# Rescheduling the tail of the graph pipeline: banks and order of the last aggregation, spread of VectorE work over the steps, a split input-load semaphore, and finer waits in the second linear layer

A Trainium2 kernel in raw Bass, reviewed for correctness before it was run.

## The reference

~~~python
import numpy as np
import jax
import jax.numpy as jnp
def _softmax(x, axis=-1):
    return jax.nn.softmax(x, axis=axis)
def _gelu(x):
    return jax.nn.gelu(x, approximate=True)
def _silu(x):
    return jax.nn.silu(x)
def _sigmoid(x):
    return jax.nn.sigmoid(x)
def _layernorm(x, axis=-1, eps=1e-05):
    m = jnp.mean(x, axis=axis, keepdims=True)
    v = jnp.var(x, axis=axis, keepdims=True)
    return (x - m) / jnp.sqrt(v + eps)
def _scatter_add(tgt, idx, src, axis=0):
    return tgt.at[idx].add(src)
def _segment_sum(src, seg, n):
    return jax.ops.segment_sum(src, seg, n)
kernel_name = 'mk_adj_preln_d2_adj_r2_5af60e'
def setup_inputs(seed: int=0):
    np.random.seed(seed)
    _w = jnp.asarray
    def _rec_inputs():
        import jax
        import jax.numpy as jnp
        _gk = jax.random.key(seed)
        x = -0.000125 + 0.9999 * jax.random.normal(jax.random.fold_in(_gk, 1), (8, 1024, 128), jnp.float32)
        _a = jax.random.bernoulli(jax.random.fold_in(_gk, 2), 0.0078125, (1024, 1024))
        _a = jnp.logical_or(_a, jnp.swapaxes(_a, -1, -2))
        _a = jnp.logical_or(_a, jnp.eye(1024, dtype=bool))
        _af = _a.astype(jnp.float32)
        _af = _af * jax.random.uniform(jax.random.fold_in(_gk, 3), (1024, 1024), jnp.float32, 0.05, 0.000488281)
        adj = _af
        return (x, adj)
    x, adj = _rec_inputs()
    def _L0_gnn_setup():
        import jax, jax.numpy as jnp
        import numpy as np
        B, T, D, H = (64, 1024, 128, 128)
        MAX_SKIP = 4
        def _lstm_last(Wih, Whh, bih, bhh, xs):
            N, _, Hd = xs.shape
            bias = bih + bhh
            def step(carry, x_t):
                h, c = carry
                g = x_t @ Wih.T + h @ Whh.T + bias
                i, f, gg, o = jnp.split(g, 4, axis=-1)
                c = jax.nn.sigmoid(f) * c + jax.nn.sigmoid(i) * jnp.tanh(gg)
                h = jax.nn.sigmoid(o) * jnp.tanh(c)
                return ((h, c), None)
            init = (jnp.zeros((N, Hd), xs.dtype), jnp.zeros((N, Hd), xs.dtype))
            (h_last, _), _ = jax.lax.scan(step, init, jnp.swapaxes(xs, 0, 1))
            return h_last
        key = jax.random.key(seed)
        ks = jax.random.split(key, 8)
        s = 0.05
        x = jax.random.normal(ks[0], (B, T, D), jnp.float32)
        adj = jax.random.uniform(ks[1], (T, T), jnp.float32) / T
        Wg0 = jax.random.normal(ks[2], (D, H), jnp.float32) * s
        bg0 = jnp.zeros((H,), jnp.float32)
        Wg1 = jax.random.normal(ks[3], (H, H), jnp.float32) * s
        bg1 = jnp.zeros((H,), jnp.float32)
        Wih = jax.random.normal(ks[4], (MAX_SKIP, 4 * H, H), jnp.float32) * s
        Whh = jax.random.normal(ks[5], (MAX_SKIP, 4 * H, H), jnp.float32) * s
        bih = jax.random.normal(ks[6], (MAX_SKIP, 4 * H), jnp.float32) * s
        bhh = jax.random.normal(ks[7], (MAX_SKIP, 4 * H), jnp.float32) * s
        return dict(x=x, adj=adj, Wg0=Wg0, bg0=bg0, Wg1=Wg1, bg1=bg1, Wih=Wih, Whh=Whh, bih=bih, bhh=bhh)
    _L0_gnn_all = _L0_gnn_setup()
    _L0_gnn_in = {k: v for k, v in _L0_gnn_all.items() if k in ('Wg0', 'bg0', 'Wg1', 'bg1', 'Wih', 'Whh', 'bih', 'bhh')}
    del _L0_gnn_all
    def _L1_gnn_setup():
        import jax, jax.numpy as jnp
        import numpy as np
        EPS = 1e-05
        def _batchnorm(x, gamma, beta):
            mu = jnp.mean(x, axis=0)
            var = jnp.var(x, axis=0)
            return (x - mu) * jax.lax.rsqrt(var + EPS) * gamma + beta
        key = jax.random.key(seed)
        ks = jax.random.split(key, 4)
        b, n, d, h, o = (32, 1024, 128, 256, 128)
        features = jax.random.normal(ks[0], (b, n, d), dtype=jnp.float32)
        A = jax.random.uniform(ks[1], (n, n), dtype=jnp.float32)
        lim1 = float(np.sqrt(6.0 / (d + h)))
        W1 = jax.random.uniform(ks[2], (h, d), minval=-lim1, maxval=lim1, dtype=jnp.float32)
        b1 = jnp.zeros((h,), jnp.float32)
        lim2 = float(np.sqrt(6.0 / (h + o)))
        W2 = jax.random.uniform(ks[3], (o, h), minval=-lim2, maxval=lim2, dtype=jnp.float32)
        b2 = jnp.zeros((o,), jnp.float32)
        g1 = jnp.ones((h,), jnp.float32)
        be1 = jnp.zeros((h,), jnp.float32)
        g2 = jnp.ones((o,), jnp.float32)
        be2 = jnp.zeros((o,), jnp.float32)
        return {'features': features, 'A': A, 'W1': W1, 'b1': b1, 'g1': g1, 'be1': be1, 'W2': W2, 'b2': b2, 'g2': g2, 'be2': be2}
    _L1_gnn_all = _L1_gnn_setup()
    _L1_gnn_in = {k: v for k, v in _L1_gnn_all.items() if k in ('W1', 'b1', 'g1', 'be1', 'W2', 'b2', 'g2', 'be2')}
    del _L1_gnn_all
    return {'x': x, 'adj': adj, 'L0_gnn_Wg0': _L0_gnn_in['Wg0'], 'L0_gnn_bg0': _L0_gnn_in['bg0'], 'L0_gnn_Wg1': _L0_gnn_in['Wg1'], 'L0_gnn_bg1': _L0_gnn_in['bg1'], 'L0_gnn_Wih': _L0_gnn_in['Wih'], 'L0_gnn_Whh': _L0_gnn_in['Whh'], 'L0_gnn_bih': _L0_gnn_in['bih'], 'L0_gnn_bhh': _L0_gnn_in['bhh'], 'L1_gnn_W1': _L1_gnn_in['W1'], 'L1_gnn_b1': _L1_gnn_in['b1'], 'L1_gnn_g1': _L1_gnn_in['g1'], 'L1_gnn_be1': _L1_gnn_in['be1'], 'L1_gnn_W2': _L1_gnn_in['W2'], 'L1_gnn_b2': _L1_gnn_in['b2'], 'L1_gnn_g2': _L1_gnn_in['g2'], 'L1_gnn_be2': _L1_gnn_in['be2']}
def reference(x, adj, L0_gnn_Wg0, L0_gnn_bg0, L0_gnn_Wg1, L0_gnn_bg1, L0_gnn_Wih, L0_gnn_Whh, L0_gnn_bih, L0_gnn_bhh, L1_gnn_W1, L1_gnn_b1, L1_gnn_g1, L1_gnn_be1, L1_gnn_W2, L1_gnn_b2, L1_gnn_g2, L1_gnn_be2):
    import jax
    import jax.numpy as jnp
    def _L0_gnn_ref(x, adj, Wg0, bg0, Wg1, bg1, Wih, Whh, bih, bhh):
        import jax, jax.numpy as jnp
        import numpy as np
        B, T, D, H = (64, 1024, 128, 128)
        MAX_SKIP = 4
        def _lstm_last(Wih, Whh, bih, bhh, xs):
            N, _, Hd = xs.shape
            bias = bih + bhh
            def step(carry, x_t):
                h, c = carry
                g = x_t @ Wih.T + h @ Whh.T + bias
                i, f, gg, o = jnp.split(g, 4, axis=-1)
                c = jax.nn.sigmoid(f) * c + jax.nn.sigmoid(i) * jnp.tanh(gg)
                h = jax.nn.sigmoid(o) * jnp.tanh(c)
                return ((h, c), None)
            init = (jnp.zeros((N, Hd), xs.dtype), jnp.zeros((N, Hd), xs.dtype))
            (h_last, _), _ = jax.lax.scan(step, init, jnp.swapaxes(xs, 0, 1))
            return h_last
        h = jax.nn.relu(jnp.einsum('ts,bsh->bth', adj, x @ Wg0 + bg0))
        h = jax.nn.relu(jnp.einsum('ts,bsh->bth', adj, h @ Wg1 + bg1))
        Bv, Tv, Hd = h.shape
        for p in range(1, MAX_SKIP + 1):
            nw = Tv // p
            wins = h[:, :nw * p, :].reshape(Bv * nw, p, Hd)
            last = _lstm_last(Wih[p - 1], Whh[p - 1], bih[p - 1], bhh[p - 1], wins)
            idx = jnp.arange(nw) * p + (p - 1)
            h = h.at[:, idx, :].set(last.reshape(Bv, nw, Hd))
        return h
    def _L1_gnn_ref(features, A, W1, b1, g1, be1, W2, b2, g2, be2):
        import jax, jax.numpy as jnp
        import numpy as np
        EPS = 1e-05
        def _batchnorm(x, gamma, beta):
            mu = jnp.mean(x, axis=0)
            var = jnp.var(x, axis=0)
            return (x - mu) * jax.lax.rsqrt(var + EPS) * gamma + beta
        b, n, d = features.shape
        A_norm = A + jnp.eye(n, dtype=A.dtype)
        deg = jnp.sum(A_norm, axis=0) + jnp.sum(A_norm, axis=1) - jnp.diagonal(A_norm)
        dinv = jax.lax.rsqrt(deg)
        A_hat = A_norm * dinv[:, None] * dinv[None, :]
        agg = jnp.einsum('nm,bmd->bnd', A_hat, features)
        x = agg.reshape(-1, d)
        h = jax.nn.relu(_batchnorm(x @ W1.T + b1, g1, be1))
        out = h @ W2.T + b2
        out = _batchnorm(out, g2, be2)
        return out.reshape(b, n, -1)
    h = jnp.maximum(_layernorm(x, axis=-1), 0.0)
    x = x + _L0_gnn_ref(h, adj, L0_gnn_Wg0, L0_gnn_bg0, L0_gnn_Wg1, L0_gnn_bg1, L0_gnn_Wih, L0_gnn_Whh, L0_gnn_bih, L0_gnn_bhh)
    h = jnp.maximum(_layernorm(x, axis=-1), 0.0)
    x = x + _L1_gnn_ref(h, adj, L1_gnn_W1, L1_gnn_b1, L1_gnn_g1, L1_gnn_be1, L1_gnn_W2, L1_gnn_b2, L1_gnn_g2, L1_gnn_be2)
    return x
_drawn_inputs = setup_inputs
def setup_inputs(seed=0):
    import zlib
    import numpy as np
    out = dict(_drawn_inputs(seed))
    spreads = {'L0_gnn_bg0': (0.0, 0.8),
     'L0_gnn_bg1': (0.0, 0.8),
     'L1_gnn_b1': (0.0, 0.8),
     'L1_gnn_g1': (1.0, 0.2),
     'L1_gnn_be1': (0.0, 0.1),
     'L1_gnn_b2': (0.0, 0.8),
     'L1_gnn_g2': (1.0, 0.2),
     'L1_gnn_be2': (0.0, 0.1)}
    factors = {'L0_gnn_Wg0': 8.0, 'L0_gnn_Wg1': 8.0, 'L0_gnn_Wih': 6.115, 'L0_gnn_Whh': 8.0}
    for name, (base, spread) in spreads.items():
        noise = np.random.default_rng([zlib.crc32(name.encode()), seed]).standard_normal(out[name].shape)
        drawn = base * np.exp(spread * noise) if base else spread * noise
        out[name] = jnp.asarray(drawn.astype(out[name].dtype))
    for name, factor in factors.items():
        out[name] = (out[name] * factor).astype(out[name].dtype)
    return out
~~~

## The kernel before

This version passed the check below.

Parts that the change does not touch are left out, as marked.

~~~python
from contextlib import ExitStack
import concourse.bass as bass
from concourse import mybir
ALU = mybir.AluOpType
ACT = mybir.ActivationFunctionType
AX = mybir.AxisListType.X
F32 = mybir.dt.float32
F32R = mybir.dt.float32r
P = 128
B, T, D, H = 8, 1024, 128, 128
F = 256
NT = T // P
CH = 512
NC = T // CH
TPC = CH // P
MAX_SKIP = 4
EPS = 1e-5
GATES = 4
IN, FORGET, CELL, OUT = range(GATES)
class Step:
    def __init__(self, p, s, first_column, windows):
        self.p, self.s, self.first_column, self.windows = p, s, first_column, windows
# ... lines 23 to 28 left out
FIRST_CONSTS, CONSTS = 3, 15
EARLY_TILES = 4
BACK_ORDER = list(range(B // 2, B - 1)) + list(range(B // 2))
def even(n):
    return n + n % 2
ALL_TILES = range(NT)
FIRST_TILES, LAST_TILES = range(TPC), range(TPC, NT)
STEPS = [Step(1, 0, c * CH, CH) for c in range(NC)]
for _p in range(2, MAX_SKIP + 1):
    STEPS += [Step(_p, _s, _s, even(T // _p)) for _s in range(_p)]
NS = len(STEPS)
TW = max(even(T // p) * p for p in range(1, MAX_SKIP + 1))
GATE_USES = [(k, g) for k, st in enumerate(STEPS) for g in st.gates]
NG = len(GATE_USES)
RECURRENT = [k for k, st in enumerate(STEPS) if not st.ends_windows]
NR = len(RECURRENT)
RESPLIT = [k for k, st in enumerate(STEPS) if st.ends_windows and st.p < MAX_SKIP]
NX = NC + len(RESPLIT)
# ... lines 47 to 69 left out
def program(nc, x, adj_t, wg0, wg1, bg0, bg1, wih_t, whh_t, bih_t, bhh_t, w1_t, b1_t, g1_t, be1_t,
            w2_t, b2_t, g2_t, be2_t, ident_in, out):
    scratch = nc.dram_tensor("hidden_scratch", [B - 1, 2, P, T], F32, kind="Internal").ap()
    with ExitStack() as ctx:
        def sb(name, shape, dt=F32):
            return ctx.enter_context(nc.sbuf_tensor(name, shape, dt))
        def sem(name):
            return ctx.enter_context(nc.semaphore(name))
# ... lines 78 to 156 left out
        assert at[0] <= nc.sbuf_usable_end, (at[0], nc.sbuf_usable_end)
        adj_stage = [xa[:, n + 1, :, :].rearrange("p a b -> p (a b)") for n in range(NT - 1)] + [h2[:, :]]
        diag_blocks = hb[:, 0:NC, :].rearrange("p c (n d) -> p (c n) d", d=P)
        w1_stage = hb[:, 3, 0:F]
        whh_stage = [whh_first_stage[:, 0:CH], whh_first_stage[:, CH:T], cand[:, :]]
        wih_stage = [cell_tanh[:, :], cell[:, :], rec[:, :], dinv_row[:, 0:CH]]
        ps = [ctx.enter_context(nc.psum_tensor(f"bank{i}", [P, CH], F32)) for i in range(8)]
        gate_ps = ps[0:4]
        acc = ps[4:6]
        small = ps[6:8]
        def hid_bank(n, front):
            return (small + small if front is None else acc + [small[0], gate_ps[FORGET]])[n]
        def turn(g):
            return [gate_ps[FORGET], gate_ps[IN] if g.loop is None and g.base == B - 1 else acc[1]]
        OUT_SLOTS = 2 * NC
        out_slot = [feat[:, 0:CH], feat[:, CH:T], h2[:, 0:CH], h2[:, CH:T]]
        out_ps = acc + small
        z_pairs = z[:, :, :].rearrange("p (a b) t -> p a (b t)", b=2)
        xa_pairs = xa[:, :, :, :].rearrange("p (a b) (c n) d -> p a (b c) n d", b=2, c=NC)
        adj_in = [sem(f"adj_in{n}") for n in range(NT)]
        first_consts_in = sem("first_consts_in")
        consts_in, x_first_in, x_rest_in, wih_in = sem("consts_in"), sem("x_first_in"), sem("x_rest_in"), sem("wih_in")
        consts_set, consts_made = sem("consts_set"), sem("consts_made")
        adj_hi_ready, adj_lo_ready = sem("adj_hi_ready"), sem("adj_lo_ready")
        w_hi_ready, w_lo_ready = sem("w_hi_ready"), sem("w_lo_ready")
        deg_step, rowsum_ps, dinv_diag, dinv_ps, dinv_ready = (
            sem("deg_step"), sem("rowsum_ps"), sem("dinv_diag"), sem("dinv_ps"), sem("dinv_ready"))
        ln_stats, ln_moments, ln_veps, ln_rstd, ln_centred = (
            [sem(f"{name}{which}") for which in range(2)]
            for name in ("ln_stats", "ln_moments", "ln_veps", "ln_rstd", "ln_centred"))
        ln_done = sem("ln_done")
        w1_hi_set, w1_split = sem("w1_hi_set"), sem("w1_split")
        ln_scaled, norm_t, feat0 = sem("ln_scaled"), sem("norm_t"), sem("feat0")
        y_ps, y_summed, y_hi_set, y_lo_set = sem("y_ps"), sem("y_summed"), sem("y_hi_set"), sem("y_lo_set")
# ... lines 191 to 210 left out
        def periods(eng, body):
            def one(j, loop=None):
                def graph(g, last=B - 1):
                    return Graph(g, loop) if loop is not None or 0 <= g <= last else None
                body(coming=graph(j + 1), front=graph(j), lstm=graph(j - 1), ended=graph(j - 2),
# ... lines 216 to 222 left out
        def normalise_head(eng, g, which):
            eng.wait_ge(ln_moments[which], g.count(1, 1))
            eng.tensor_tensor(veps[:, which, :], moments[:, which, :, 1], eps[:, :], ALU.add).then_inc(ln_veps[which], 1)
            if which == 0:
                wait_past(eng, norm_t, g.count(NC, 0))
                wait_past(eng, f_lo_set, g.count(1, -2))
            else:
                wait_past(eng, norm_t, at_most(g.count(NC, 3 * NC), B * NC))
                wait_past(eng, f_lo_set, g.count(1, 0))
            mean = moments[:, which, :, 0].unsqueeze(2).broadcast_to([P, NT, D])
            eng.tensor_tensor(norm[:, :, :], xa[:, g.index, :, :], mean, ALU.subtract).then_inc(ln_centred[which], 1)
        def normalise_tail(eng, g):
            eng.wait_ge(ln_rstd[0], g.count(1, 1))
            eng.wait_ge(ln_centred[0], g.count(1, 1))
            scale = rstd[:, 0, :].unsqueeze(2).broadcast_to([P, NT, D])
            eng.tensor_tensor(norm[:, :, :], norm[:, :, :], scale, ALU.mult).then_inc(ln_done, 1)
        block = ctx.enter_context(nc.Block())
        @block.sync
        def _(sp):
            sp.dma_start(xa[:, 0, :, :], x[0].rearrange("(n p) d -> p n d", p=P)).then_inc(x_first_in, 16)
            for n in range(NT):
                sp.dma_start(adj_stage[n], adj_t[n * P:(n + 1) * P, :]).then_inc(adj_in[n], 16)
            for p in range(MAX_SKIP):
                sp.dma_start(wih_stage[p], wih_t[:, p, :]).then_inc(wih_in, 16)
            for p in range(1, MAX_SKIP):
                sp.dma_start(whh_stage[p - 1], whh_t[:, p, :]).then_inc(wih_in, 16)
            sp.wait_ge(adj_lo_ready, NT)
            sp.wait_ge(deg_step, NT)
            for b in range(1, B):
                sp.dma_start(xa[:, b, :, :], x[b].rearrange("(n p) d -> p n d", p=P)).then_inc(x_rest_in, 16)
            def stage(coming, front, lstm, ended, back, late):
                for g in (back, late if lstm is None else None):
                    for n in range(4 if g is not None else 0):
                        c, m = n // 2, n % 2
                        sp.wait_ge(hid_set, g.count(4, n + 1))
                        sp.dma_start(scratch[g.index, m, :, c * CH:(c + 1) * CH], hb[:, n, :]).then_inc(hid_stored[n], 16)
            periods(sp, stage)
            for b in BACK_ORDER:
                sp.wait_ge(adj_lo_free if b >= B // 2 else agg_done, 1 if b >= B // 2 else NC * B)
                for n in range(4):
                    sp.wait_ge(hid_stored[n], 16 * (B - 1 if b == B - 2 or b < B // 2 else B - 2))
                sp.dma_start(hid[:, b, :, :], scratch[b].rearrange("m p t -> p m t")).then_inc(hid_in[b], 16)
            with sp.Fori(0, B) as b:
                for c in range(NC):
                    sp.wait_ge(y_added, b * NC + c + 1)
                    sp.dma_start(out[b, c * CH:(c + 1) * CH, :].rearrange("(n p) d -> p n d", p=P),
                                 xa[:, b, c * TPC:(c + 1) * TPC, :]).then_inc(y_stored, 16)
            sp.wait_ge(y_stored, 16 * NC * B)
        @block.gpsimd
        def _(pool):
# ... lines 273 to 287 left out
            root(Graph(0), 0)
            def stage(coming, front, lstm, ended, back, late):
                if front is not None and front.loop is None and front.base == 1:
                    pool.wait_ge(deg_step, NT + 5)
                    pool.tensor_tensor(dinv[:, :], deg[:, 2, :], minus_half[:, :], ALU.pow).then_inc(dinv_diag, 1)
                if ended is not None:
                    if ended.loop is None and ended.base == B - 1:
                        for c in range(NC):
                            pool.wait_ge(ln_veps[1], ended.count(1, c + 1))
                            pool.tensor_tensor(rstd[:, 1, c * TPC:(c + 1) * TPC], veps[:, 1, c * TPC:(c + 1) * TPC],
                                               minus_half[:, 0:TPC], ALU.pow).then_inc(ln_rstd[1], 1)
                    else:
                        layernorm(ended, 1)
# ... lines 301 to 307 left out
        def _(act):
# ... lines 309 to 322 left out
            def gates(g, k):
                st = STEPS[k]
                n = st.windows
                for q in st.gates:
                    act.wait_ge(gate_done, g.count(NG, gate_used(k, q)))
                    wait_past(act, h_ready if q == OUT else cell_ready, g.count(NS, k))
                    act.activation(gate[:, q, 0:n], gate_ps[q][:, 0:n], ACT.Tanh if q == CELL else ACT.Sigmoid,
                                   bias=bias[:, (st.p - 1) * GATES + q:(st.p - 1) * GATES + q + 1]).then_inc(gate_read, 1)
                act.wait_ge(cell_ready, g.count(NS, k + 1))
                act.activation(cell_tanh[:, 0:n], cell[:, 0:n], ACT.Tanh).then_inc(tanh_ready, 1)
            def half(buffer, c):
                return buffer[:, c * CH:(c + 1) * CH]
            def first_features(g, c):
                act.wait_ge(norm_t, g.count(NC, c + 1))
                wait_past(act, y_ps, g.count(2 * NC, 0))
                act.activation(half(feat, c), small[c][:, :], ACT.Relu).then_inc(feat0, 1)
            def second_features(g, c):
                act.wait_ge(adj0_done, g.count(NC, c + 1))
                act.activation(half(feat, c), acc[c][:, :], ACT.Relu).then_inc(feat1, 1)
            def last_features(g, c):
                act.wait_ge(adj1_done, g.count(NC, c + 1))
                wait_past(act, state_split, g.count(NX, NC - NX))
                act.activation(half(h2, c), acc[c][:, :], ACT.Relu).then_inc(h2_ready, 1)
            def hidden(g, n, front):
                m = n % 2
                act.wait_ge(hid_ps, g.count(4, n + 1))
# ... lines 349 to 354 left out
                act.activation(hb[:, n, :], hid_bank(n, front)[:, :], ACT.Identity, bias=bn1[:, 0, m:m + 1]).then_inc(hid_set, 1)
            def stage(coming, front, lstm, ended, back, late):
                for k in range(NS):
                    if k == 0 and front is not None:
# ... lines 359 to 411 left out
        def _(dve):
# ... lines 413 to 453 left out
            def degrees():
# ... lines 455 to 458 left out
                for c in range(NC):
                    dve.wait_ge(rowsum_ps, c + 1)
                    dve.tensor_tensor(tiles_of(tiles, c), acc[c][:, :].rearrange("p (n d) -> p n d", d=P), eye,
                                      ALU.mult).then_inc(deg_step, 1)
                dve.wait_ge(deg_step, NT + 3)
                dve.tensor_reduce(rowsum[:, :], tiles, AX, ALU.add).then_inc(deg_step, 1)
# ... lines 465 to 470 left out
            def inverse_roots():
                dve.wait_ge(dinv_diag, 1)
                dve.wait_ge(deg_step, NT + 5)
                dve.tensor_tensor(tiles, ident[:, :].unsqueeze(1).broadcast_to([P, NT, P]),
                                  dinv[:, :].unsqueeze(2).broadcast_to([P, NT, P]), ALU.mult).then_inc(dinv_step, 1)
            def inverse_root_row():
                for c in range(NC):
                    dve.wait_ge(dinv_ps, c + 1)
                    dve.tensor_copy(half(dinv_row, c), acc[c][:, :]).then_inc(dinv_ready, 1)
            def cells(g, k):
                st = STEPS[k]
                n = st.windows
                dve.wait_ge(gate_read, g.count(NG, gate_used(k, CELL)))
                if st.zero_state:
                    dve.tensor_tensor(cell[:, 0:n], gate[:, IN, 0:n], gate[:, CELL, 0:n], ALU.mult).then_inc(cell_ready, 1)
                    return
                nth = RECURRENT.index(k - 1) + 1
                dve.tensor_tensor(cand[:, 0:n], gate[:, IN, 0:n], gate[:, CELL, 0:n], ALU.mult).then_inc(cand_ready, 1)
                dve.wait_ge(gate_read, g.count(NG, gate_used(k, FORGET)))
                dve.tensor_tensor(cell[:, 0:n], cell[:, 0:n], gate[:, FORGET, 0:n], ALU.mult).then_inc(forgot, 1)
                dve.wait_ge(cand_ready, g.count(NR, nth))
                dve.wait_ge(forgot, g.count(NR, nth))
                dve.tensor_tensor(cell[:, 0:n], cell[:, 0:n], cand[:, 0:n], ALU.add).then_inc(cell_ready, 1)
            def states(g, k):
# ... lines 495 to 499 left out
                h = st.columns(state) if st.ends_windows else rec[:, 0:n]
                dve.tensor_tensor(h, gate[:, OUT, 0:n], cell_tanh[:, 0:n], ALU.mult).then_inc(h_ready, 1)
                if k == NS - 1:
                    return
# ... lines 504 to 509 left out
            def first_split(g):
                for c in range(NC):
                    dve.wait_ge(h2_ready, g.count(NC, c + 1))
                    split(half(h2, c), half(state_hi, c), half(state_lo, c), state_hi_set, g.count(NX, c + 1), state_split)
            def source(g, which, c):
                n = which * NC + c + 1
                dve.wait_ge(y_ps, g.count(2 * NC, n))
# ... lines 517 to 519 left out
                dve.tensor_tensor(sums, small[c][:, :].rearrange("p (n d) -> p n d", d=P),
                                  bg[:, which, :].unsqueeze(1).broadcast_to([P, TPC, H]), ALU.add).then_inc(y_summed, 1)
                dve.wait_ge(y_summed, g.count(2 * NC, n))
                wait_past(dve, adj1_done if which == 0 else adj0_done, g.count(NC, 0 if which == 0 else NC))
                split(sums, tiles_of(y_hi, c), tiles_of(y_lo, c), y_hi_set, g.count(2 * NC, n), y_lo_set)
            def residual(g, c):
                dve.wait_ge(state_t, g.count(NC, c + 1))
                dve.tensor_tensor(tiles_of(xa[:, g.index], c), turn(g)[c][:, :].rearrange("p (n d) -> p n d", d=P),
                                  tiles_of(xa[:, g.index], c), ALU.add).then_inc(x1_ready, 1)
            def features(g, tiles, part):
                n = tiles.stop - tiles.start
                dve.wait_ge(ln_rstd[1], g.count(1, part))
                dve.tensor_tensor(scale[:, tiles], rstd[:, 1, tiles], dinv[:, tiles], ALU.mult).then_inc(ln_scaled, 1)
                dve.wait_ge(ln_scaled, g.count(1, part))
                dve.wait_ge(ln_centred[1], g.count(1, part))
                dve.scalar_tensor_tensor(out=norm[:, tiles, :], in0=norm[:, tiles, :], scalar=0.0,
                                         in1=scale[:, tiles].unsqueeze(2).broadcast_to([P, n, D]),
                                         op0=ALU.max, op1=ALU.mult).then_inc(f_scaled, 1)
                dve.wait_ge(f_scaled, g.count(1, part))
                wait_past(dve, agg_done, g.count(NC, 0))
                dve.tensor_copy(f_hi[:, tiles, :], norm[:, tiles, :]).then_inc(f_hi_set, 1)
            def features_lo(g, tiles, part):
                dve.wait_ge(f_hi_set, g.count(1, part))
                dve.tensor_tensor(f_lo[:, tiles, :], norm[:, tiles, :], f_hi[:, tiles, :].bitcast(F32),
                                  ALU.subtract).then_inc(f_lo_set, 1)
            def last_centred(g, c):
                tiles = slice(c * TPC, (c + 1) * TPC)
# ... lines 547 to 557 left out
                dve.tensor_tensor(veps[:, 1, tiles], moments[:, 1, tiles, 1], eps[:, tiles], ALU.add).then_inc(ln_veps[1], 1)
                dve.wait_ge(f_lo_set, g.count(1, 0))
                dve.tensor_tensor(norm[:, tiles, :], xa[:, g.index, tiles, :],
                                  moments[:, 1, tiles, 0].unsqueeze(2).broadcast_to([P, TPC, D]),
                                  ALU.subtract).then_inc(ln_centred[1], 1)
            def last_features(g, late):
                first, second = slice(0, TPC), slice(TPC, NT)
                residual(g, 0)
                last_centred(g, 0)
                residual(g, 1)
                features(g, first, 1)
                last_centred(g, 1)
                scaled_aggregate(late, 1)
                features(g, second, 2)
                features_lo(g, first, 1)
                features_lo(g, second, 2)
            def scaled_aggregate(g, c):
                dve.wait_ge(agg_done, g.count(NC, c + 1))
                wait_past(dve, y_lo_set, at_most(g.count(2 * NC, 6 * NC + c + 1), 2 * NC * B))
                wait_past(dve, agg_split, g.count(NC, c + 1 - NC))
                dve.tensor_tensor(half(unsplit, c), acc[c][:, :], half(dinv_row, c), ALU.mult).then_inc(agg_scaled, 1)
                dve.wait_ge(agg_scaled, g.count(NC, c + 1))
                wait_past(dve, hid_ps, g.count(4, 0))
                split(half(unsplit, c), half(agg_hi, c), half(agg_lo, c), agg_hi_set, g.count(NC, c + 1), agg_split)
            def hidden_stats(g):
                last = g.loop is None and g.base == B - 1
                for n in range(4):
                    c, m = n // 2, n % 2
                    dve.wait_ge(hid_set, g.count(4, n + 1))
                    fence(n)
                    at = g.base * NC + c if g.loop is None else g.loop * NC + (g.base * NC + c)
                    dve.bn_stats(hstats[:, m, at, :], last_hidden(n) if last else hb[:, n, :]).then_inc(hid_stats, 1)
            def split_weights():
                dve.wait_ge(consts_in, 16 * (CONSTS - FIRST_CONSTS))
                split(w1_stage, w1_hi[:, :], w1_lo[:, :], w1_hi_set, 1, w1_split)
                dve.tensor_tensor(bias[:, :], bias_in[:, 0, :], bias_in[:, 1, :], ALU.add).then_inc(consts_made, 1)
                for n, (lo, stage_, hi) in enumerate(
                        [(wih_lo[:, p, :], wih_stage[p], wih_hi[:, p, :]) for p in range(MAX_SKIP)]
                        + [(whh_lo[:, p, :], whh_stage[p], whh_hi[:, p, :]) for p in range(MAX_SKIP - 1)]):
                    dve.wait_ge(w_hi_ready, n + 1)
                    dve.tensor_tensor(lo, stage_, hi.bitcast(F32), ALU.subtract).then_inc(w_lo_ready, 1)
                dve.wait_ge(w_lo_ready, 2 * MAX_SKIP - 1)
            def stage(coming, front, lstm, ended, back, late):
                start = front is not None and front.loop is None and front.base == 0
                second = front is not None and front.loop is None and front.base == 1
                third = front is not None and front.loop is None and front.base == 2
                alone = lstm is None and not start
                for k in range(NS):
                    if lstm is not None:
                        cells(lstm, k)
                    if k == NS - 1 and front is not None:
                        first_split(front)
                    if lstm is not None:
                        states(lstm, k)
                    if k == 1 and ended is not None and not alone:
                        residual(ended, 0)
                        residual(ended, 1)
                    if k == 1 and front is not None:
                        source(front, 0, 0)
                        source(front, 0, 1)
                        if start:
                            split_adjacency(range(EARLY_TILES, NT))
                            diagonal()
                    if k == 2 and back is not None:
                        scaled_aggregate(back, 0)
                    if k == 2 and ended is not None and not alone:
                        ln_moments_of(ended, 1)
                    if k == (3 if front is not None else 4) and back is not None:
                        scaled_aggregate(back, 1)
                    if k == 2 and second:
                        degrees()
                    if k == 4 and second:
                        inverse_roots()
                    if k == 2 and third:
                        inverse_root_row()
                    if k == 4 and start:
                        split_weights()
                    if k == 4 and ended is not None and not alone:
                        features(ended, slice(0, NT), 1)
                        features_lo(ended, slice(0, NT), 1)
                    if k in (5, 6) and front is not None:
                        source(front, 1, k - 5)
                    if k == 9 and back is not None:
                        hidden_stats(back)
                    if k == 7 and coming is not None:
                        if start:
                            dve.wait_ge(x_rest_in, 16 * (B - 1))
                        ln_moments_of(coming, 0)
                    if k == 9 and late is not None and not alone:
                        scaled_aggregate(late, 0)
                if alone:
                    last_features(ended, late)
                    hidden_stats(late)
                    scaled_aggregate(ended, 0)
                    scaled_aggregate(ended, 1)
                    hidden_stats(ended)
            periods(dve, stage)
            def batchnorm(which, all_stats, weights, ready):
                w = len(all_stats)
# ... lines 657 to 661 left out
                dve.wait_ge(bn_rstd, which + 1)
                dve.tensor_tensor(bns[:, 0:w], bnr[:, 0:w], weights[:, 1, :], ALU.mult).then_inc(bn_own, 1)
                dve.wait_ge(bn_own, 3 * which + 2)
                dve.tensor_tensor(bnu[:, 0:w], bnm[:, 0:w, 0], bns[:, 0:w], ALU.mult).then_inc(bn_own, 1)
                dve.wait_ge(bn_own, 3 * which + 3)
                dve.tensor_tensor(bnt[:, 0:w], weights[:, 2, :], bnu[:, 0:w], ALU.subtract).then_inc(ready, 1)
            dve.wait_ge(hid_stats, 4 * B)
            batchnorm(0, [hstats[:, m, :, :].rearrange("p n s -> p (n s)") for m in range(2)], bn1, bn1_ready)
            for n in range(B * NC):
                dve.wait_ge(z_ps, n + 1)
                piece = z[:, ([B - 1] + BACK_ORDER)[n // NC], (n % NC) * CH:(n % NC + 1) * CH]
                dve.tensor_scalar(piece, gate_ps[n % 4][:, :], bn2[:, 0, 0:1], None, ALU.add).then_inc(z_set, 1)
                dve.wait_ge(z_set, n + 1)
                dve.bn_stats(zstats[:, n, :], piece).then_inc(z_stats, 1)
# ... lines 676 to 685 left out
        def _(pe):
            def product(bank, left, right, first=True, last=True):
                (a_hi, a_lo), (b_hi, b_lo) = left, right
                pe.matmul(bank, a_hi, b_hi, start=first, stop=False)
                pe.matmul(bank, a_hi, b_lo, start=False, stop=False)
                return pe.matmul(bank, a_lo, b_hi, start=False, stop=last)
            def step(g, k):
# ... lines 693 to 695 left out
                for q in st.gates:
# ... lines 697 to 704 left out
                    if st.zero_state:
                        last.then_inc(gate_done, 1)
                if not st.zero_state:
                    pe.wait_ge(rec_split, g.count(NR, RECURRENT.index(k - 1) + 1))
                    for q in st.gates:
                        at = slice(q * H, (q + 1) * H)
                        product(gate_ps[q][:, 0:n], (whh_hi[:, st.p - 2, at], whh_lo[:, st.p - 2, at]),
                                (rec_hi[:, 0:n], rec_lo[:, 0:n]), first=False).then_inc(gate_done, 1)
            def transposed(banks, c, tile):
                for i in range(TPC):
# ... lines 715 to 728 left out
                    transposed(turn(g), c, lambda n: state[:, n * P:(n + 1) * P]).then_inc(state_t, 1)
            def linear(g, which, c):
                if which == 0:
                    pe.wait_ge(feat0, g.count(NC, c + 1))
                else:
                    pe.wait_ge(feat1, g.count(NC, c + 1))
                    pe.wait_ge(y_summed, g.count(2 * NC, c + 1))
                for i in range(TPC):
                    n = c * TPC + i
                    last = pe.matmul(small[c][:, i * P:(i + 1) * P], feat[:, n * P:(n + 1) * P], wg[:, which, :],
                                     start=True, stop=True)
                last.then_inc(y_ps, 1)
            def plus_identity(c, n, part):
                if n // TPC == c:
                    i = n % TPC
                    pe.matmul(acc[c][:, i * P:(i + 1) * P], part[:, n, :], ident_r[:, :], start=False, stop=False)
            def aggregate_hi(c, hi, tiles, with_identity=False):
                for n in tiles:
                    pe.matmul(acc[c][:, :], hi[:, n, :], adj_hi[:, n, c * CH:(c + 1) * CH], start=n == 0, stop=False)
                    pe.matmul(acc[c][:, :], hi[:, n, :], adj_lo[:, n, c * CH:(c + 1) * CH], start=False, stop=False)
                    if with_identity:
                        plus_identity(c, n, hi)
            def aggregate_lo(c, lo, tiles, with_identity=False):
                for n in tiles:
                    if with_identity:
                        plus_identity(c, n, lo)
                    last = pe.matmul(acc[c][:, :], lo[:, n, :], adj_hi[:, n, c * CH:(c + 1) * CH], start=False,
                                     stop=n == NT - 1)
                return last
            def bank_free(g, which, c):
                if which == 0:
                    wait_past(pe, agg_scaled, g.count(NC, c + 1 - 3 * NC))
                    wait_past(pe, h2_ready, g.count(NC, c + 1 - NC))
                    if c == 1:
                        wait_past(pe, x1_ready, g.count(NC, c + 1 - 2 * NC))
                else:
                    pe.wait_ge(feat1, g.count(NC, c + 1))
                    wait_past(pe, hid_set, g.count(4, c + 1 - 3 * 4))
            def convolution_hi(g, which, c, tiles=ALL_TILES):
                if 0 in tiles:
                    bank_free(g, which, c)
                for part in range(NC):
                    of_part = [n for n in tiles if n // TPC == part]
                    if of_part:
                        pe.wait_ge(y_hi_set, g.count(2 * NC, which * NC + part + 1))
                        aggregate_hi(c, y_hi, of_part)
            def first_convolution_hi():
                pe.wait_ge(y_hi_set, NC)
                for n in range(NT):
                    pe.wait_ge(adj_lo_ready, n + 1)
                    for c in range(NC):
                        aggregate_hi(c, y_hi, [n])
            def convolution_lo(g, which, c, tiles=ALL_TILES):
                pe.wait_ge(y_lo_set, g.count(2 * NC, which * NC + NC))
                last = aggregate_lo(c, y_lo, tiles)
                if NT - 1 in tiles:
                    last.then_inc(adj0_done if which == 0 else adj1_done, 1)
            def last_aggregate():
                g = Graph(B - 1)
                for c in range(NC):
                    pe.wait_ge(agg_scaled, g.count(NC, c + 1 - NC))
                for half_ in range(NC):
                    pe.wait_ge(f_hi_set, g.count(1, half_ + 1))
                    for n in range(half_ * TPC, (half_ + 1) * TPC):
                        for c in range(NC):
                            last = pe.matmul(acc[c][:, :], f_hi[:, n, :], adj_lo[:, n, c * CH:(c + 1) * CH],
                                             start=n == 0, stop=False)
                last.then_inc(adj_lo_free, 1)
                for c in range(NC):
                    for n in range(NT):
                        pe.matmul(acc[c][:, :], f_hi[:, n, :], adj_hi[:, n, c * CH:(c + 1) * CH], start=False, stop=False)
                        plus_identity(c, n, f_hi)
                    pe.wait_ge(f_lo_set, g.count(1, NC))
                    aggregate_lo(c, f_lo, ALL_TILES, with_identity=True).then_inc(agg_done, 1)
            def normalised_hi(g, c, ended=None, tiles=ALL_TILES):
                if 0 in tiles:
                    pe.wait_ge(f_hi_set, g.count(1, 1))
                    wait_past(pe, h2_ready, at_most(g.count(NC, 2 * NC + c + 1), B * NC))
                    wait_past(pe, agg_scaled, g.count(NC, c + 1 - NC))
                    if c == 1 and ended is not None:
                        pe.wait_ge(x1_ready, ended.count(NC, c + 1))
                aggregate_hi(c, f_hi, tiles, with_identity=True)
            def normalised_lo(g, c):
                pe.wait_ge(f_lo_set, g.count(1, 1))
                aggregate_lo(c, f_lo, ALL_TILES, with_identity=True).then_inc(agg_done, 1)
            def hidden(g, n, front):
                c, m = n // 2, n % 2
                pe.wait_ge(agg_split, g.count(NC, c + 1))
                if front is None:
                    pe.wait_ge(hid_set, g.count(4, n - 1))
                elif n < 2:
                    pe.wait_ge(feat1, front.count(NC, n + 1))
                elif n == 2:
                    pe.wait_ge(y_summed, front.count(2 * NC, NC + 1))
                else:
                    pe.wait_ge(gate_read, g.count(NG, 2 * NG + gate_used(6, FORGET)))
                product(hid_bank(n, front)[:, :], (w1_hi[:, m * P:(m + 1) * P], w1_lo[:, m * P:(m + 1) * P]),
                        (agg_hi[:, c * CH:(c + 1) * CH], agg_lo[:, c * CH:(c + 1) * CH])).then_inc(hid_ps, 1)
            def row_sums(c):
                pe.wait_ge(h2_ready, c + 1)
                for n in range(NT):
                    pe.matmul(acc[c][:, :], ones_r[:, :], adj_hi[:, n, c * CH:(c + 1) * CH], start=n == 0, stop=False)
                    last = pe.matmul(acc[c][:, :], ones_r[:, :], adj_lo[:, n, c * CH:(c + 1) * CH], start=False,
                                     stop=n == NT - 1)
                last.then_inc(rowsum_ps, 1)
            def spread_inverse_roots(c):
                pe.wait_ge(dinv_step, 3)
                pe.wait_ge(h2_ready, NC + c + 1)
                if c == 1:
                    pe.wait_ge(x1_ready, c + 1)
                pe.matmul(acc[c][:, :], ones[:, :], spread[:, c * CH:(c + 1) * CH], start=True, stop=True).then_inc(dinv_ps, 1)
            def stage(coming, front, lstm, ended, back, late):
                start = front is not None and front.loop is None and front.base == 0
                second = front is not None and front.loop is None and front.base == 1
                third = front is not None and front.loop is None and front.base == 2
                for k in range(NS):
# ... lines 845 to 879 left out
                    if k == 5 and front is not None:
                        convolution_lo(front, 0, 1)
                        if start:
                            pe.wait_ge(consts_in, 16 * (CONSTS - FIRST_CONSTS))
                        linear(front, 1, 0)
                    if k == 6 and front is not None:
# ... lines 886 to 902 left out
                        if k == 6:
                            normalised_hi(late, 0, tiles=FIRST_TILES)
                        if k == 7:
                            normalised_hi(late, 0, tiles=LAST_TILES)
                        if k == 8:
                            normalised_lo(late, 0)
                        if k == 9:
                            normalised_hi(late, 1, tiles=FIRST_TILES)
                        if k == 10:
                            normalised_hi(late, 1, tiles=LAST_TILES)
                if late is not None and lstm is None:
                    normalised_lo(late, 1)
                    for n in range(4):
                        hidden(late, n, front)
                    last_aggregate()
                    for n in range(4):
                        hidden(ended, n, front)
                if start:
                    pe.wait_ge(consts_made, 2)
                    pe.wait_ge(w1_split, 1)
                    pe.wait_ge(w_lo_ready, 2 * MAX_SKIP - 1)
            pe.wait_ge(first_consts_in, 16 * FIRST_CONSTS)
            pe.wait_ge(consts_set, 6)
            periods(pe, stage)
            for n in range(B * NC):
                b, c = ([B - 1] + BACK_ORDER)[n // NC], n % NC
                pe.wait_ge(hid_relu, 2 * n + 2 if n < NC else 2 * (n // NC) + 4)
                if n >= 4:
                    pe.wait_ge(z_set, n - 3)
                for m in range(2):
                    last = pe.matmul(gate_ps[n % 4][:, :], w2[:, m, :], hid[:, b, m, c * CH:(c + 1) * CH],
                                     start=m == 0, stop=m == 1)
                last.then_inc(z_ps, 1)
            def output(pair):
                for n in range(OUT_SLOTS):
                    pe.wait_ge(y_set, pair.count(OUT_SLOTS, n + 1))
                    wait_past(pe, y_added, pair.count(OUT_SLOTS, n + 1 - OUT_SLOTS))
                    transposed(out_ps, n, lambda i: out_slot[n][:, i % TPC * P:(i % TPC + 1) * P]).then_inc(y_t, 1)
            output(Graph(0))
            with pe.Fori(0, B // 2 - 1) as i:
                output(Graph(1, i))
def kernel(x, adj, L0_gnn_Wg0, L0_gnn_bg0, L0_gnn_Wg1, L0_gnn_bg1, L0_gnn_Wih, L0_gnn_Whh, L0_gnn_bih, L0_gnn_bhh,
           L1_gnn_W1, L1_gnn_b1, L1_gnn_g1, L1_gnn_be1, L1_gnn_W2, L1_gnn_b2, L1_gnn_g2, L1_gnn_be2):
# ... lines 946 to 960 left out
    for name, a in laid.items():
        a = np.ascontiguousarray(a)
        arrays[f"{name}_dram"] = a
        args[name] = nc.dram_tensor(f"{name}_dram", a.shape, mybir.dt.from_np(a.dtype), kind="ExternalInput").ap()
    out = nc.dram_tensor("out_dram", (B, T, D), F32, kind="ExternalOutput").ap()
# ... lines 966 to 969 left out
~~~

## The change

The change shortens the serial end of the kernel. The last graph's aggregation moves out of the `acc` banks into two gate banks that the finished LSTM no longer needs, so it can start before the previous graph's second half has been evacuated. VectorE work of a period (`source`, `ln_moments_of`, `features`, `features_lo`) is spread over more LSTM steps so that the recurrence is held up less. Graph 1's input gets its own semaphore so that its layernorm need not wait for graphs 2 to 7, and the second linear layer waits for each half of its hidden features separately.

~~~diff
--- before.py
+++ after.py
@@ -165,8 +165,10 @@
         acc = ps[4:6]
         small = ps[6:8]
         def hid_bank(n, front):
             return (small + small if front is None else acc + [small[0], gate_ps[FORGET]])[n]
+        def agg_bank(g, c):
+            return [gate_ps[CELL], gate_ps[OUT]][c] if g.loop is None and g.base == B - 1 else acc[c]
         def turn(g):
             return [gate_ps[FORGET], gate_ps[IN] if g.loop is None and g.base == B - 1 else acc[1]]
         OUT_SLOTS = 2 * NC
         out_slot = [feat[:, 0:CH], feat[:, CH:T], h2[:, 0:CH], h2[:, CH:T]]
@@ -174,9 +176,10 @@
         z_pairs = z[:, :, :].rearrange("p (a b) t -> p a (b t)", b=2)
         xa_pairs = xa[:, :, :, :].rearrange("p (a b) (c n) d -> p a (b c) n d", b=2, c=NC)
         adj_in = [sem(f"adj_in{n}") for n in range(NT)]
         first_consts_in = sem("first_consts_in")
-        consts_in, x_first_in, x_rest_in, wih_in = sem("consts_in"), sem("x_first_in"), sem("x_rest_in"), sem("wih_in")
+        consts_in, wih_in = sem("consts_in"), sem("wih_in")
+        x_first_in, x_second_in, x_rest_in = sem("x_first_in"), sem("x_second_in"), sem("x_rest_in")
         consts_set, consts_made = sem("consts_set"), sem("consts_made")
         adj_hi_ready, adj_lo_ready = sem("adj_hi_ready"), sem("adj_lo_ready")
         w_hi_ready, w_lo_ready = sem("w_hi_ready"), sem("w_lo_ready")
         deg_step, rowsum_ps, dinv_diag, dinv_ps, dinv_ready = (
@@ -248,9 +251,10 @@
                 sp.dma_start(whh_stage[p - 1], whh_t[:, p, :]).then_inc(wih_in, 16)
             sp.wait_ge(adj_lo_ready, NT)
             sp.wait_ge(deg_step, NT)
             for b in range(1, B):
-                sp.dma_start(xa[:, b, :, :], x[b].rearrange("(n p) d -> p n d", p=P)).then_inc(x_rest_in, 16)
+                sp.dma_start(xa[:, b, :, :],
+                             x[b].rearrange("(n p) d -> p n d", p=P)).then_inc(x_second_in if b == 1 else x_rest_in, 16)
             def stage(coming, front, lstm, ended, back, late):
                 for g in (back, late if lstm is None else None):
                     for n in range(4 if g is not None else 0):
                         c, m = n // 2, n % 2
@@ -566,17 +570,17 @@
                 last_centred(g, 0)
                 residual(g, 1)
                 features(g, first, 1)
                 last_centred(g, 1)
+                features(g, second, 2)
                 scaled_aggregate(late, 1)
-                features(g, second, 2)
                 features_lo(g, first, 1)
                 features_lo(g, second, 2)
             def scaled_aggregate(g, c):
                 dve.wait_ge(agg_done, g.count(NC, c + 1))
                 wait_past(dve, y_lo_set, at_most(g.count(2 * NC, 6 * NC + c + 1), 2 * NC * B))
                 wait_past(dve, agg_split, g.count(NC, c + 1 - NC))
-                dve.tensor_tensor(half(unsplit, c), acc[c][:, :], half(dinv_row, c), ALU.mult).then_inc(agg_scaled, 1)
+                dve.tensor_tensor(half(unsplit, c), agg_bank(g, c)[:, :], half(dinv_row, c), ALU.mult).then_inc(agg_scaled, 1)
                 dve.wait_ge(agg_scaled, g.count(NC, c + 1))
                 wait_past(dve, hid_ps, g.count(4, 0))
                 split(half(unsplit, c), half(agg_hi, c), half(agg_lo, c), agg_hi_set, g.count(NC, c + 1), agg_split)
             def hidden_stats(g):
@@ -611,17 +615,16 @@
                         states(lstm, k)
                     if k == 1 and ended is not None and not alone:
                         residual(ended, 0)
                         residual(ended, 1)
-                    if k == 1 and front is not None:
-                        source(front, 0, 0)
-                        source(front, 0, 1)
-                        if start:
+                    if k in (1, 2) and front is not None:
+                        source(front, 0, k - 1)
+                        if start and k == 2:
                             split_adjacency(range(EARLY_TILES, NT))
                             diagonal()
                     if k == 2 and back is not None:
                         scaled_aggregate(back, 0)
-                    if k == 2 and ended is not None and not alone:
+                    if k == 3 and ended is not None and not alone:
                         ln_moments_of(ended, 1)
                     if k == (3 if front is not None else 4) and back is not None:
                         scaled_aggregate(back, 1)
                     if k == 2 and second:
@@ -631,18 +634,21 @@
                     if k == 2 and third:
                         inverse_root_row()
                     if k == 4 and start:
                         split_weights()
-                    if k == 4 and ended is not None and not alone:
+                    if k == (4 if front is not None else 5) and ended is not None and not alone:
                         features(ended, slice(0, NT), 1)
+                    if k == (4 if front is not None else 6) and ended is not None and not alone:
                         features_lo(ended, slice(0, NT), 1)
                     if k in (5, 6) and front is not None:
                         source(front, 1, k - 5)
                     if k == 9 and back is not None:
                         hidden_stats(back)
-                    if k == 7 and coming is not None:
+                    if k == (6 if start else 7) and coming is not None:
                         if start:
-                            dve.wait_ge(x_rest_in, 16 * (B - 1))
+                            dve.wait_ge(x_second_in, 16)
+                        if second:
+                            dve.wait_ge(x_rest_in, 16 * (B - 2))
                         ln_moments_of(coming, 0)
                     if k == 9 and late is not None and not alone:
                         scaled_aggregate(late, 0)
                 if alone:
@@ -737,23 +743,24 @@
                     n = c * TPC + i
                     last = pe.matmul(small[c][:, i * P:(i + 1) * P], feat[:, n * P:(n + 1) * P], wg[:, which, :],
                                      start=True, stop=True)
                 last.then_inc(y_ps, 1)
-            def plus_identity(c, n, part):
+            def plus_identity(bank, c, n, part):
                 if n // TPC == c:
                     i = n % TPC
-                    pe.matmul(acc[c][:, i * P:(i + 1) * P], part[:, n, :], ident_r[:, :], start=False, stop=False)
+                    pe.matmul(bank[:, i * P:(i + 1) * P], part[:, n, :], ident_r[:, :], start=False, stop=False)
             def aggregate_hi(c, hi, tiles, with_identity=False):
                 for n in tiles:
                     pe.matmul(acc[c][:, :], hi[:, n, :], adj_hi[:, n, c * CH:(c + 1) * CH], start=n == 0, stop=False)
                     pe.matmul(acc[c][:, :], hi[:, n, :], adj_lo[:, n, c * CH:(c + 1) * CH], start=False, stop=False)
                     if with_identity:
-                        plus_identity(c, n, hi)
-            def aggregate_lo(c, lo, tiles, with_identity=False):
+                        plus_identity(acc[c], c, n, hi)
+            def aggregate_lo(c, lo, tiles, identity_bank=None):
+                bank = acc[c] if identity_bank is None else identity_bank
                 for n in tiles:
-                    if with_identity:
-                        plus_identity(c, n, lo)
-                    last = pe.matmul(acc[c][:, :], lo[:, n, :], adj_hi[:, n, c * CH:(c + 1) * CH], start=False,
+                    if identity_bank is not None:
+                        plus_identity(bank, c, n, lo)
+                    last = pe.matmul(bank[:, :], lo[:, n, :], adj_hi[:, n, c * CH:(c + 1) * CH], start=False,
                                      stop=n == NT - 1)
                 return last
             def bank_free(g, which, c):
                 if which == 0:
@@ -782,25 +789,20 @@
                 pe.wait_ge(y_lo_set, g.count(2 * NC, which * NC + NC))
                 last = aggregate_lo(c, y_lo, tiles)
                 if NT - 1 in tiles:
                     last.then_inc(adj0_done if which == 0 else adj1_done, 1)
-            def last_aggregate():
-                g = Graph(B - 1)
-                for c in range(NC):
-                    pe.wait_ge(agg_scaled, g.count(NC, c + 1 - NC))
-                for half_ in range(NC):
-                    pe.wait_ge(f_hi_set, g.count(1, half_ + 1))
-                    for n in range(half_ * TPC, (half_ + 1) * TPC):
-                        for c in range(NC):
-                            last = pe.matmul(acc[c][:, :], f_hi[:, n, :], adj_lo[:, n, c * CH:(c + 1) * CH],
-                                             start=n == 0, stop=False)
-                last.then_inc(adj_lo_free, 1)
-                for c in range(NC):
-                    for n in range(NT):
-                        pe.matmul(acc[c][:, :], f_hi[:, n, :], adj_hi[:, n, c * CH:(c + 1) * CH], start=False, stop=False)
-                        plus_identity(c, n, f_hi)
-                    pe.wait_ge(f_lo_set, g.count(1, NC))
-                    aggregate_lo(c, f_lo, ALL_TILES, with_identity=True).then_inc(agg_done, 1)
+            def last_hi(half_tiles, part):
+                pe.wait_ge(f_hi_set, B - 1 + part)
+                for n in half_tiles:
+                    for c in range(NC):
+                        bank = agg_bank(Graph(B - 1), c)
+                        pe.matmul(bank[:, :], f_hi[:, n, :], adj_hi[:, n, c * CH:(c + 1) * CH], start=n == 0, stop=False)
+                        last = pe.matmul(bank[:, :], f_hi[:, n, :], adj_lo[:, n, c * CH:(c + 1) * CH], start=False, stop=False)
+                        plus_identity(bank, c, n, f_hi)
+                return last
+            def last_lo(c):
+                pe.wait_ge(f_lo_set, B - 1 + NC)
+                aggregate_lo(c, f_lo, ALL_TILES, agg_bank(Graph(B - 1), c)).then_inc(agg_done, 1)
             def normalised_hi(g, c, ended=None, tiles=ALL_TILES):
                 if 0 in tiles:
                     pe.wait_ge(f_hi_set, g.count(1, 1))
                     wait_past(pe, h2_ready, at_most(g.count(NC, 2 * NC + c + 1), B * NC))
@@ -809,9 +811,9 @@
                         pe.wait_ge(x1_ready, ended.count(NC, c + 1))
                 aggregate_hi(c, f_hi, tiles, with_identity=True)
             def normalised_lo(g, c):
                 pe.wait_ge(f_lo_set, g.count(1, 1))
-                aggregate_lo(c, f_lo, ALL_TILES, with_identity=True).then_inc(agg_done, 1)
+                aggregate_lo(c, f_lo, ALL_TILES, acc[c]).then_inc(agg_done, 1)
             def hidden(g, n, front):
                 c, m = n // 2, n % 2
                 pe.wait_ge(agg_split, g.count(NC, c + 1))
                 if front is None:
@@ -911,11 +913,16 @@
                         if k == 10:
                             normalised_hi(late, 1, tiles=LAST_TILES)
                 if late is not None and lstm is None:
                     normalised_lo(late, 1)
-                    for n in range(4):
-                        hidden(late, n, front)
-                    last_aggregate()
+                    hidden(late, 0, front)
+                    hidden(late, 1, front)
+                    last_hi(FIRST_TILES, 1)
+                    last_hi(LAST_TILES, 2).then_inc(adj_lo_free, 1)
+                    hidden(late, 2, front)
+                    hidden(late, 3, front)
+                    last_lo(0)
+                    last_lo(1)
                     for n in range(4):
                         hidden(ended, n, front)
                 if start:
                     pe.wait_ge(consts_made, 2)
@@ -925,12 +932,12 @@
             pe.wait_ge(consts_set, 6)
             periods(pe, stage)
             for n in range(B * NC):
                 b, c = ([B - 1] + BACK_ORDER)[n // NC], n % NC
-                pe.wait_ge(hid_relu, 2 * n + 2 if n < NC else 2 * (n // NC) + 4)
                 if n >= 4:
                     pe.wait_ge(z_set, n - 3)
                 for m in range(2):
+                    pe.wait_ge(hid_relu, 2 * n + m + 1 if n < NC else 4 + 2 * (n // NC - 1) + m + 1)
                     last = pe.matmul(gate_ps[n % 4][:, :], w2[:, m, :], hid[:, b, m, c * CH:(c + 1) * CH],
                                      start=m == 0, stop=m == 1)
                 last.then_inc(z_ps, 1)
             def output(pair):
~~~

## The check

The check is the build for the chip, then a run in the instruction-level simulator with its race detector on. The run must end, and the outputs must be finite and agree with the reference within bounds. The ways it can end:

A. it passes
B. a data race: two accesses to the same memory (SBUF, PSUM or DRAM) that nothing orders, a PSUM bank conflict among them
C. a semaphore race: a wait that different increments can meet, or an increment or clear that is not ordered with a wait and can change what the wait sees
D. deadlock or hang: instructions wait on each other for ever, whether the build finds the cycle, the simulator stops, or the run times out
E. NaN or inf turns up in an output or on the way
F. wrong values: finite, but they differ from the reference by more than the check allows
G. a read of memory that was never written or still holds another tile's data, or an access out of bounds
H. the build refuses the kernel: no space, an operand or instruction that the hardware rules do not allow, or a check of the builder such as low-precision accumulation
I. the chip stops the program with an error

## The review, before the run

Taken in order of risk.

**Banks of the last aggregate.** `agg_bank` gives graph B-1 `gate_ps[CELL]` and `gate_ps[OUT]`. Their last users are the step-10 gates of graph 7, which ScalarE reads. `last_hi` has no wait on `gate_read`, but it waits `f_hi_set, B - 1 + part`. VectorE sets that after `residual`, which needs `state_t`, and after its own step-10 state, which needs the gates and `tanh_ready`. So the ScalarE reads come first.

No one else holds these banks in that period. `turn` uses FORGET and IN, `hid_bank(n, None)` uses `small`, and the evacuation of graph B-2 stays in `acc[1]`. The old `agg_scaled` wait guarded `acc` and is no longer needed. The z loop reuses CELL and OUT at n = 2 and 3. By then TensorE has waited `agg_split` for graph 7, which follows VectorE's read.

**Accumulation.** Each bank gets `start=n == 0` once, on the first whole-bank matmul. The adj_lo, identity and `last_lo` matmuls follow without start, and the stop is at n = 7. The hi, lo and identity terms all remain. `hidden(late, 2)` and `hidden(late, 3)` fall between, but in `small`.

**Order in the last period.**
- VectorE runs features(first), features(second), scaled_aggregate(late, 1), then the two lo parts.
- TensorE runs normalised_lo(late, 1), hidden(late, 0..1), last_hi twice, hidden(late, 2..3), last_lo twice, hidden(ended).
- `features` needs `agg_done` 14, from normalised_lo. last_hi needs `f_hi_set` 8 and 9. hidden(late, 2) needs `agg_split` 14, set after both. last_lo needs `f_lo_set` 9. No cycle appears.
- `f_hi` and `f_lo` are overwritten only after `agg_done` 14.
- `agg_hi` for graph 7 is overwritten only after `hid_ps` 28, and hidden(late, 3) precedes last_lo(0).

**adj_lo_free.** `last` in `last_hi` is the final adj_lo matmul (n = 7, c = 1). The identity matmul after it reads no adj_lo, and matmuls complete in order. Later work reads only adj_hi. The sync queue also stores graph 6's hidden halves before it reaches the reloads.

**Moved `source(front, 0, 1)`.** It now follows cells(2) and states(2). The danger is TensorE waiting for this half before it issues step 2. The convolution that needs it first passes `bank_free`, which waits `agg_scaled` of `back`. VectorE already did that scaling at k = 2, after cells(2), so the convolution sits behind step 2. `linear(front, 1, …)` comes at k = 5 and k = 6. The `unsplit` order, source before scaled_aggregate of the same half, is kept.

**Period j = B.** Features at k = 5 and lo at k = 6 feed normalised_hi at k = 6 and normalised_lo at k = 8. VectorE needs only steps 5 and 6 by then. ln_moments at k = 3 precedes features, and GpSimd sits between them on `ln_moments`, `ln_rstd` and `ln_centred`.

**Input loads.** `x_second_in` gets one DMA: 16 against a wait of 16. `x_rest_in` gets b = 2..7: 96 against `16 * (B - 2)` = 96. The k = 6 wait covers graph 1 and the wait in `second` covers graph 2 onward. GpSimd reads xa only after `ln_moments`, so it inherits the order. A wait for 112 left in an omitted part would hang, but none is visible.

**hid_relu.** Graph 7 waits for 1, 2, 3, 4. The next graph waits for 5 and 6, and the last for 17 and 18, which equals 4 + 2·7. The upper value of each pair equals the old wait. The new lower value assumes that the half m = 0 is activated before m = 1. That loop is not shown. Scale and bias are per-partition and differ by m, so two activations per graph must be one per half, and c, m order matches the rest of the code. This is the place that deserves the least trust.

**Helpers.** All visible callers of `plus_identity` and `aggregate_lo` match the new signatures. No new SBUF is used, and one semaphore is added.

Chances: A 0.87, B 0.04, C 0.01, D 0.04, E 0.005, F 0.015, G 0.01, H 0.005, I 0.005.

Forecast: A

## The result

The version passed the check.

## Why

No earlier try and no run with a part left out is shown. The explanation rests on the code and the pass.

**Banks of the last aggregate.** `agg_bank` sends graph 7 to `gate_ps[CELL]` and `gate_ps[OUT]`. In that period `turn` holds FORGET and IN, `hid_bank` holds `small`, and graph 6's second half stays in `acc[1]`. `last_hi` has no wait on the gate reads, but `pe.wait_ge(f_hi_set, B - 1 + part)` comes late in VectorE's order. Before that increment VectorE has passed `cells` of the last step, which waits on `gate_read`, and `residual`, which waits on `state_t`. The waits inside `states`, which cover the OUT bank, are on lines left out; the race detector's silence supports them.

At the other end, the z loop writes CELL at n = 2 and OUT at n = 3. Before it, `hidden(ended, 3)` makes TensorE wait `agg_split` 16, which follows VectorE's read of both banks.

Keeping `acc` with the new order and no `agg_scaled` wait would have let `start=n == 0` write `acc[1]` before `scaled_aggregate(late, 1)` had read it. Leaving `acc[c][:, :]` in `scaled_aggregate` would have scaled graph 6's sums as graph 7's.

**Sums.** Each bank is started once, by a whole-bank matmul at n = 0. The adj_lo and identity terms and `last_lo` add to it. The interleaved `hidden(late, 2)` and `hidden(late, 3)` write other banks, so their start flags clear nothing here.

**Order between the engines.** VectorE code order is both `features`, then `scaled_aggregate(late, 1)`, then both `features_lo`. TensorE code order is `normalised_lo(late, 1)`, `hidden(late, 0)` and `hidden(late, 1)`, both `last_hi`, `hidden(late, 2)` and `hidden(late, 3)`, then both `last_lo`. `features` needs `agg_done` 14 from the first of these. `last_hi` needs `f_hi_set` 8 and 9, `hidden(late, 2)` needs `agg_split` 14, and `last_lo` needs `f_lo_set` 9. Each of these waits is met by something that comes earlier when the two orders are merged.

**adj_lo_free.** The increment sits on the n = 7, c = 1 matmul with `adj_lo`. Within `last_hi` only an identity matmul follows it, and `last_lo` reads `adj_hi`. Placed after the first `last_hi`, it would no longer have covered the `adj_lo` reads of the second. Only sync's earlier waits on graph 6's `hid_set`, which follow `hidden(late, 3)`, would then have held back the reload into `hid`; the semaphore's name suggests that the two share memory.

**Period 8, the drain with the last LSTM.** `features` at k = 5 and `features_lo` at k = 6 come before `normalised_hi` at k = 6 and `normalised_lo` at k = 8. Had `features_lo` come after `cells` of step 9, TensorE could have stood in `normalised_lo` while VectorE waited for step 9's gates. That would hang unless the lines left out issue the step earlier.

**Input loads.** `x_second_in` gets one DMA, 16 against 16. `x_rest_in` gets six, 96 against `16 * (B - 2)`. Waiting for 16 on one semaphore shared by all seven loads would have been wrong: the Trainium skill's page on DMA says increments of a later transfer can fill the count before the first has landed.

**hid_relu.** Graph 7 waits for 1 to 4, and each later graph of the z loop for 4 + 2(r - 1) + m + 1, with r = `n // NC`. The m = 1 value equals the old wait. The m = 0 value needs half 0 to be finished first, by a loop left out. The pass supports that order but does not show the line.

Not settled: whether the new schedule is faster, and how much slack the moved VectorE work has.

## On a chip

The Trainium skill's page on PSUM says two engines on one bank and quadrant at once raise an error and give wrong data. The reuse of CELL and OUT therefore rests on the semaphore chains in the code; no run on a chip is shown. Nothing shown tells whether the schedule saves time there.

## The review in hindsight

The forecast was right. What decided it was following the two moved resources to both ends of their lives: the gate banks from the last gate reads through `f_hi_set` to the z loop behind `agg_split`, and `adj_lo` to the exact matmul that carries `adj_lo_free`. The wait cycle was tested by writing out both engines' orders and putting numbers to the main waits.

Two steps were thinner than they read. "its own step-10 state, which needs the gates and `tanh_ready`" was stated as fact, while the waits at the head of `states` are on lines left out. The argument for the moved `source` leaned on `agg_scaled` of `back`, which says nothing directly about early periods without a `back`. It carries over if TensorE keeps the same place per k there, which lines left out decide. Neither gap changed the outcome.

The `hid_relu` order was rightly named as the least trusted place, since the loop that increments it is left out.

## What to carry to other kernels

When a result moves to another PSUM bank and a wait is dropped with it, find the new bank's last reader before the first write and its next writer after the last read, and name the semaphore that covers each. When work moves on two in-order engines at once, write both orders down and check that every wait is met by something issued earlier. To wait for one DMA out of several in flight at once, give it its own semaphore: the DMA skill page says a shared count can be filled by a later transfer in flight.
